# A change to a kernel

A Trainium2 kernel in raw Bass. Each change is traced through the code before it is run; then its result is given, and at the end why.

## The inputs

From the reference program:

~~~python
kernel_name = 'mk_flamingo_gated_d1_seqx_r8_7691e2'
~~~

The reference program's inputs, by name, type and shape:

~~~text
x: float32 [8, 56, 128]
ctx_1024: float32 [8, 1500, 128]
g_xattn: float32 [1]
g_ffn: float32 [1]
L0_xattn_w_q: float32 [128, 128]
L0_xattn_w_k: float32 [128, 128]
L0_xattn_w_v: float32 [128, 128]
L0_xattn_w_o: float32 [128, 128]
L0_ffn_gate_w: float32 [8, 128]
L0_ffn_gate_up_w: float32 [8, 1024, 128]
L0_ffn_down_w: float32 [8, 128, 512]
~~~

## The kernel

This version passes the check below. Parts that the changes do not touch are left out, as marked.

~~~python
from contextlib import ExitStack
import concourse.bass as bass
from concourse import mybir
B, TQ, D = 8, 56, 128
TK = 1500
H, HD = 16, 8
E, F = 8, 512
EPS = 1e-5
SCALE = HD ** -0.5
TOK = B * TQ
NR = 4
RT = TOK // NR
KT = -(-TK // 128)
LAST = TK - 128 * (KT - 1)
KPAD = 128 * KT
NCH = 3
CK = 512
PARTS = [(0, CK), (CK, TK - CK)]
G, GC = 4, 4 * TQ
NP, PC = 8, 2 * TQ
SC = H * TQ
VP = 17
VW = VP * (NP - 1) + 32
HP = NP // 2
MR = 96
# ... lines 26 to 36 stand in the diff
def chunk(n):
    return CK * n, min(CK, TK - CK * n)
def max_product(n, first):
    if first and n < HP:
# ... lines 41 to 44 left out
def flamingo_block(nc, x, ctxT, g_attn, g_ffn, wqT, wkT, wvT, woT, gwT, guT, dnT, out):
    f32, f32r = mybir.dt.float32, mybir.dt.float32r
    ALU, ACT, AX = mybir.AluOpType, mybir.ActivationFunctionType, mybir.AxisListType
    with ExitStack() as stack:
        def sb(name, shape, dt=f32):
            return stack.enter_context(nc.sbuf_tensor(name, shape, dt))
        def pb(name, shape):
            return stack.enter_context(nc.psum_tensor(name, shape, f32))
        def sem(name):
            return stack.enter_context(nc.semaphore(name))
        kx = sb("kx", [128, 4, 2, KPAD], f32r)
        qx = sb("qx", [128, 2, G, GC], f32r)
        q_parts = sb("q_parts", [MR, G, TOK], f32r)
        k_high = sb("k_high", [128, KPAD], f32r)
        k_low = sb("k_low", [128, KPAD], f32r)
# ... lines 60 to 66 stand in the diff
        part_max = sb("part_max", [PC, HP, NCH])
        neg_max = sb("neg_max", [PC, HP])
        neg_max_parts = sb("neg_max_parts", [PC, 2, HP], f32r)
        wq_sb, wk_sb, wv_sb = sb("wq_sb", [D, G, MR]), sb("wk_sb", [D, D]), sb("wv_sb", [D, D])
        wo_sb = sb("wo_sb", [128, 4, D])
        gw_sb = sb("gw_sb", [D, E])
# ... lines 73 to 76 left out
        xnT = sb("xnT", [D, TOK])
# ... lines 78 to 83 left out
        gates = sb("gates", [128, 2])
        tanh_g = sb("tanh_g", [128, 2])
        ident = sb("ident", [128, 128])
# ... lines 87 to 90 left out
        pair_mask = sb("pair_mask", [2 * HP, HP])
        scratch = sb("scratch", [128, 1])
        expert_sel = sb("expert_sel", [16, E, 128], f32r)
        expert_now = sb("expert_now", [16, 2, 128], f32r)
        before = sb("before", [RT, E, E])
# ... lines 96 to 101 left out
        combT = q_parts[0:16, 0, :]
# ... lines 103 to 109 left out
        hact_parts = kx_flat[:, 12 * F:12 * F + 2 * FT * TOK].rearrange("p (j s t) -> p j s t", j=FT, s=2)
        x_high = kx_flat[:, 12 * F + 2 * FT * TOK:12 * F + (2 * FT + 1) * TOK]
        x_low = kx_flat[:, 12 * F + (2 * FT + 1) * TOK:12 * F + (2 * FT + 2) * TOK]
        x_expert_high = k_high[:, 0:2 * TOK].rearrange("p (a t) -> p a t", a=2)
# ... lines 114 to 132 stand in the diff
        ctx_begun = [sem("ctx_begun0"), sem("ctx_begun1")]
        ctx_loaded = [sem("ctx_loaded0"), sem("ctx_loaded1")]
        kx_begun = [sem("kx_begun0"), sem("kx_begun1")]
        kx_loaded = [[sem(f"kx_loaded{u}{g}") for g in range(2)] for u in range(4)]
# ... lines 137 to 139 left out
        q_done, q_high_saved, q_low_saved = map(sem, ("q_done", "q_high_saved", "q_low_saved"))
        k_done, k_saved, k_low_saved = map(sem, ("k_done", "k_saved", "k_low_saved"))
        v_done, v_saved = map(sem, ("v_done", "v_saved"))
        kx_ones, ones_moved, qx_ready = map(sem, ("kx_ones", "ones_moved", "qx_ready"))
        scores_done, exp_done, pv_done = map(sem, ("scores_done", "exp_done", "pv_done"))
        max_done, max_taken = map(sem, ("max_done", "max_taken"))
        nm_step = sem("nm_step")
        o_saved, o_norm_ready = map(sem, ("o_saved", "o_norm_ready"))
        ln_step, tanh_ready = map(sem, ("ln_step", "tanh_ready"))
        wo_done, x1_ready = map(sem, ("wo_done", "x1_ready"))
        logits_done, logits_exp, router_step, comb_ready = map(sem, ("logits_done", "logits_exp", "router_step", "comb_ready"))
        combT_done, combT_saved = map(sem, ("combT_done", "combT_saved"))
# ... lines 152 to 157 left out
        def bc(ap, shape):
            return ap.to_broadcast(shape)
        def nxt(i, par, k):
            return i + (par + k) // 2, (par + k) % 2
        def batch(i, par):
            return 2 * i + par
        def unit(i, par, h):
            return 4 * i + 2 * par + h
        def ring(u, k):
            return RING0 + RING * u + k
        def ahead(i, par, h, k):
            i1, par1 = nxt(i, par, (h + k) // 2)
            return i1, par1, (h + k) % 2
# ... lines 171 to 182 left out
        def move_keys(eng, slot, h, g, part, landed):
            start, size = part
            for row, src in ((0, k_high), (1, k_low), (2, k_high)):
                r = 32 * (2 * h + g)
                eng.dma_start(kx[32 * row:32 * row + 32, slot, g, start:start + size].bitcast(f32),
                              src[r:r + 32, start:start + size].bitcast(f32)).then_inc(landed, 16)
        @block.sync
        def _(sp):
            def move_unit(par, h):
                for g in range(2):
                    move_keys(sp, 2 * par + h, h, g, (0, TK), kx_loaded[2 * par + h][g])
            def ones_rows(slot):
                ones = kx[MR:KR, 0, 0, :].bitcast(f32).unsqueeze(1)
                sp.dma_start(kx[MR:KR, slot, :, :].bitcast(f32), bc(ones, [KR - MR, 2, KPAD])).then_inc(ones_moved, 16)
            sp.dma_start(x_sb[:, :, :], x).then_inc(x_loaded, 16)
            sp.dma_start(wk_sb[:, :], wkT).then_inc(wk_loaded, 16)
            sp.dma_start(ctx_sb[:, 0, 0:CK], ctxT[0][:, 0:CK]).then_inc(ctx_begun[0], 16)
            sp.dma_start(ctx_sb[:, 0, CK:2 * CK], ctxT[0][:, CK:2 * CK]).then_inc(ctx_begun[1], 16)
            sp.dma_start(ctx_sb[:, 0, 2 * CK:TK], ctxT[0][:, 2 * CK:TK]).then_inc(ctx_loaded[0], 16)
            sp.dma_start(ctx_sb[:, 1, 0:TK], ctxT[1]).then_inc(ctx_loaded[1], 16)
            sp.wait_ge(k_low_saved, 1)
            for g in range(2):
                move_keys(sp, 0, 0, g, PARTS[0], kx_begun[g])
            sp.wait_ge(k_low_saved, NCH)
            for g in range(2):
# ... lines 208 to 213 stand in the diff
            sp.wait_ge(v_done, NCH)
            sp.dma_start(ctx_sb[:, 0, 0:TK], ctxT[2]).then_inc(ctx_loaded[0], 16)
            sp.wait_ge(k_low_saved, 2 * NCH)
            move_unit(1, 0)
            move_unit(1, 1)
            def body(i, par, ctx_next=True):
                b = batch(i, par)
                if ctx_next:
# ... lines 222 to 230 stand in the diff
                sp.dma_start(gu_sb[:, e, :], guT[:, e, :]).then_inc(ffn_loaded, 16)
                sp.dma_start(dn_sb[:, e, :, :], dnT[:, e, :, :]).then_inc(ffn_loaded, 16)
            with sp.Fori(0, 2) as i:
# ... lines 234 to 239 left out
            sp.wait_ge(out_ready, NR)
            sp.dma_start(out, out_sb[:, :, :]).then_inc(stored, 16)
            sp.wait_ge(stored, 16)
        @block.gpsimd
        def _(pool):
# ... lines 245 to 278 left out
            def stage(b, par, h):
                block_diagonal(nc.gpsimd, b, par, h).then_inc(qx_ready, 1)
            def k_rest(b, n):
                start, size = chunk(n)
                pool.wait_ge(k_saved, 2 * (NCH * b + n + 1))
                nc.gpsimd.tensor_tensor(k_low[:, start:start + size], k_full[:, start:start + size],
                                        k_high[:, start:start + size].bitcast(f32), ALU.subtract
                                        ).then_inc(k_low_saved, 1)
            pool.wait_ge(mask_ready, 1)
            pool.wait_ge(q_low_saved, G)
# ... lines 289 to 294 left out
            for s in range(2):
                for i in range(2):
                    for j in range(4):
# ... lines 298 to 304 stand in the diff
                nc.gpsimd.tensor_tensor(o_norm[:, i, 2 * h:2 * h + 2, par, :],
                                        o_sb[:, PC * h:PC * h + PC].rearrange(half, s=2),
                                        inv_den[:, PC * h:PC * h + PC].rearrange(half, s=2), ALU.mult
# ... lines 308 to 326 stand in the diff
            def weights_rest(kind, e, par, made):
                pool.wait_ge(weights_high, made)
# ... lines 329 to 331 left out
            def select(e, par):
                nc.gpsimd.tensor_copy(expert_now[:, par, :], expert_sel[:, e, :].bitcast(f32)).then_inc(select_ready, 1)
# ... lines 334 to 343 stand in the diff
            pool.wait_ge(var_ready, 3)
            nc.gpsimd.tensor_tensor(rstd[:, NR - 1:NR], var_eps[:, NR - 1:NR], minus_half[:, NR - 1:NR], ALU.pow
                                    ).then_inc(rstd_ready, 1)
            weights_rest(GATE, 2, 0, len(FIRST_WEIGHTS))
            def expert(i, par, split_gate=True):
                e = batch(i, par)
                pool.wait_ge(up_done, FT * e + 1)
# ... lines 351 to 363 left out
        def _(act):
            act.dma_start(wq_sb[:, :, :], wqT).then_inc(wq_loaded, 16)
            act.dma_start(wv_sb[:, :], wvT).then_inc(wv_loaded, 16)
            act.dma_start(gates[:, 0:1], g_attn.partition_broadcast(128)).then_inc(g_loaded, 16)
# ... lines 368 to 374 stand in the diff
                nc.scalar.activation(k_high[:, start:start + size], bank[:, 0:size], ACT.Copy
                                     ).then_inc(k_saved, 1 if whole else 2)
                if whole:
                    nc.scalar.activation(k_full[:, start:start + size], bank[:, 0:size], ACT.Copy).then_inc(k_saved, 1)
            def keys_moved(i, par):
                for h in range(2):
                    for g in range(2):
                        act.wait_ge(kx_loaded[2 * par + h][g], MOVES * (i + 1))
            def v_copy(b, par, n):
                act.wait_ge(v_done, 3 * b + n + 1)
# ... lines 385 to 399 stand in the diff
                act.wait_ge(q_done, g + 1)
                nc.scalar.activation(q_parts[:, g, :], q_banks[g][0:MR, 0:TOK], ACT.Copy).then_inc(q_high_saved, 1)
            k_copy(0, 0, score_ps[:, 0, :], whole=False)
            act.wait_ge(xT_done, 1)
            nc.scalar.activation(xnT[:, :], misc_ps[:, 0:TOK], ACT.Copy).then_inc(xT_saved, 1)
            k_copy(0, 1, score_ps[:, 1, :], whole=False)
            q_copy(0)
            q_copy(1)
# ... lines 408 to 468 stand in the diff
            nc.scalar.activation(xnT[:, OWN:TOK], xT_ps[:, OWN:TOK], ACT.Copy).then_inc(xT_saved, 1)
# ... lines 470 to 482 stand in the diff
                def next_gelu(j):
                    if gates:
                        gelu(e + 2, par, j)
                for j in range(FT):
                    act.wait_ge(hact_full, FT * e + j + 1)
                    nc.scalar.activation(hact_parts[:, j, 0, :], hact[:, j, :], ACT.Copy).then_inc(hact_high, 1)
# ... lines 489 to 509 left out
        def _(dve):
            ln = [0]
            def layer_norm(src, turn, first, end):
# ... lines 513 to 522 left out
                dve.wait_ge(rstd_ready, turn)
                for r in range(first, end):
                    nc.vector.tensor_scalar(xn[:, r, :], src[:, r, :], mean_var[:, r, 0:1], rstd[:, r:r + 1],
                                            ALU.subtract, ALU.mult).then_inc(xn_ready, 1)
            def attended(turn, first, end):
                for r in range(first, end):
                    dve.wait_ge(wo_done, turn - 1)
                    nc.vector.scalar_tensor_tensor(x1[:, r, :], token_banks[r][0:RT, :], tanh_g[0:RT, 0:1],
                                                   x_sb[:, r, :], ALU.mult, ALU.add).then_inc(x1_ready, 1)
                dve.wait_ge(x1_ready, end)
                layer_norm(x1, turn, first, end)
            def k_rest(b, n, bank):
                start, size = chunk(n)
                dve.wait_ge(k_saved, 2 * (NCH * b + n + 1))
# ... lines 537 to 548 stand in the diff
                dve.wait_ge(nm_step, 3 * v + 1)
                nc.vector.tensor_copy(neg_max_parts[:, 0, :], neg_max[:, :]).then_inc(nm_step, 1)
                dve.wait_ge(nm_step, 3 * v + 2)
# ... lines 552 to 571 stand in the diff
            nc.vector.memset(wo_sb[:, :, :], 0.0).then_inc(wo_cleared, 1)
# ... lines 573 to 577 left out
            def q_rest(g):
                dve.wait_ge(q_high_saved, g + 1)
                low = q_parts[64:MR, g, :]
                nc.vector.tensor_tensor(low, q_banks[g][64:MR, 0:TOK], low.bitcast(f32),
                                        ALU.subtract).then_inc(q_low_saved, 1)
# ... lines 583 to 586 left out
            k_rest(0, 2, score_ps[:, 2, :])
            dve.wait_ge(mask_ready, 1)
            dve.wait_ge(q_low_saved, 2)
            block_diagonal(nc.vector, 0, 0, 0).then_inc(qx_ready, 1)
# ... lines 591 to 617 stand in the diff
                attention(i, 1, 0)
                attention(i, 1, 1)
            attention(3, 0, 0)
# ... lines 621 to 628 stand in the diff
            nc.vector.memset(zeros.bitcast(f32), 0.0).then_inc(zeros_ready, 1)
            steps = [0]
            def serial(ins):
                steps[0] += 1
# ... lines 633 to 639 stand in the diff
            dve.wait_ge(logits_exp, 1)
            serial(nc.vector.tensor_reduce(row8[:, 1, :], pr[:, :, :], AX.X, ALU.add))
            serial(nc.vector.reciprocal(row8[:, 2, :], row8[:, 1, :]))
            serial(nc.vector.tensor_tensor(pr[:, :, :], pr[:, :, :], bc(row8[:, 2, :].unsqueeze(2), big), ALU.mult))
# ... lines 644 to 702 left out
            for r in range(NR):
                dve.wait_ge(yT_done, r + 1)
                nc.vector.scalar_tensor_tensor(out_sb[:, r, :], out_banks[r][0:RT, 0:D], tanh_g[0:RT, 1:2],
                                               x1[:, r, :], ALU.mult, ALU.add).then_inc(out_ready, 1)
        @block.tensor
        def _(pe):
            def k_project(b, par, n, bank):
                start, size = chunk(n)
                nc.tensor.matmul(bank[:, 0:size], wk_sb[:, :], ctx_sb[:, par, start:start + size],
                                 start=True, stop=True).then_inc(k_done, 1)
            def v_project(par, n):
                for k in range(4):
                    t = 4 * n + k
# ... lines 716 to 738 stand in the diff
                if n == 0:
# ... lines 740 to 791 stand in the diff
            pe.wait_ge(consts, 1)
            for r in range(NR):
                pe.wait_ge(xn_ready, r + 1)
                last = nc.tensor.matmul(misc_ps[:, RT * r:RT * r + RT], xn[:, r, :], ident[0:RT, 0:RT],
                                        start=True, stop=True)
            last.then_inc(xT_done, 1)
# ... lines 798 to 806 left out
            pe.wait_ge(ctx_loaded[0], 16)
# ... lines 808 to 811 left out
            v_project(0, 0)
            pe.wait_ge(q_low_saved, 2)
            for n in range(UM):
                if n < HP and n % 2 == 0:
# ... lines 816 to 883 stand in the diff
                        last = nc.tensor.matmul(token_banks[r][0:RT, :], o_norm[:, r, n, :, :].rearrange("p b c -> p (b c)"),
                                                wo_sb[:, n, :], start=(n == 0), stop=(n == 3))
                last.then_inc(wo_done, 1)
            def transpose_tokens(first, end, ready):
                for r in range(first, end):
                    pe.wait_ge(xn_ready, ready + r + 1)
# ... lines 890 to 923 stand in the diff
                nc.tensor.matmul(out, w_high, low, start=False, stop=False, skip_group_check=True)
# ... lines 925 to 927 left out
            def gate(par, j):
                product3(gate_banks[j % 2][:, 0:TOK], *parts(GATE, par, j), x_high, x_low).then_inc(gate_done, 1)
            def spread_weight(e, par):
                pe.wait_ge(select_ready, e + 1)
                nc.tensor.matmul(max_ps[:, par, 0:TOK], expert_now[:, par, :], combT, start=True, stop=True
                                 ).then_inc(bc_done, 1)
            pe.wait_ge(x_split, 1)
            for n in range(2 * FT):
# ... lines 936 to 942 stand in the diff
                if n % FT == 0:
                    pe.wait_ge(weights_low, n // FT + 1)
# ... lines 945 to 947 left out
            pe.wait_ge(combT_saved, 1)
# ... lines 949 to 951 left out
            def expert(i, par, gates=True, more=True):
                e = batch(i, par)
                def up(j):
                    if j >= NB:
                        pe.wait_ge(hact_full, FT * e + j - NB + 1)
                    product3(up_banks[j % NB][:, 0:TOK], *parts(UP, par, j), x_expert_high[:, par, :],
                             x_expert_low[:, par, :]).then_inc(up_done, 1)
                def next_gate(j):
                    if gates:
                        pe.wait_ge(gelu_ready, FT * (e + 2) + j - 1)
# ... lines 962 to 1017 left out
~~~

## The check

Each version is built for the chip and then run in the instruction-level simulator with its race detector on. The run must end, and the outputs must be finite and agree with the reference within bounds. A version can fail by a data race, a semaphore race, a deadlock, NaN or inf, wrong values, a read of memory that it has not written, or a refusal by the build. The simulator fills memory that was never written with NaN and refuses most reads of bytes that still belong to an earlier tile.

## Change 1, to the kernel above

~~~diff
--- before.py
+++ after.py
@@ -26,11 +26,15 @@
 KR = MR + 2 * HP
 MOVES = 16 * 3
 NU = 2 * B
-PAIRS = KT // 2
-TRIOS = KT // 4
+RUN = 4
+RUNS = KT // RUN
+FIRST_EXP = 3
+FIRST_NORM = 3
 UM = NCH * HP
-RING = UM + 2
-RING0 = UM + 6
+AHEAD = UM // 2
+RING = UM + 3
+RING0 = UM + AHEAD + 3
+TAIL = 7
 NB = 3
 FT = F // 128
 OWN = (NR - 1) * RT
@@ -60,7 +64,7 @@
         k_full = sb("k_full", [128, KPAD])
         ctx_sb = sb("ctx_sb", [128, 2, KPAD])
         v_sb = sb("v_sb", [128, 2, KT, VW])
-        probs = sb("probs", [128, 4, 2, SC // 2])
+        probs = sb("probs", [128, 8, GC * 2])
         o_sb = sb("o_sb", [128, 2 * PC])
         o_norm = sb("o_norm", [128, NR, 4, 2, TQ])
         inv_den = sb("inv_den", [128, 2 * PC])
@@ -114,19 +118,19 @@
         x_expert_low = k_low[:, 0:2 * TOK].rearrange("p (a t) -> p a t", a=2)
         zeros = k_high[:, 2 * TOK:2 * TOK + 128]
         x_expert = k_full[:, 0:TOK]
-        hact = probs[:, 0:2, :, :].rearrange("p a b t -> p (a b) t")
+        hact = probs[:, 0:FT, :]
         gelu_sb = v_sb[:, :, :, :].rearrange("k a t c -> k (a t c)")[:, 0:2 * FT * TOK].rearrange(
             "p (a j t) -> p a j t", a=2, j=FT)
         yT = o_flat[:, 2 * TOK:3 * TOK]
-        score_ps = pb("score_ps", [128, 4, 512])
-        max_ps = pb("max_ps", [128, 2, 512])
+        score_ps = pb("score_ps", [128, 3, 512])
+        max_ps = pb("max_ps", [128, 3, 512])
         o_ps = pb("o_ps", [128, 512])
         misc_ps = pb("misc_ps", [128, 512])
-        q_banks = [max_ps[:, 0, :], max_ps[:, 1, :], score_ps[:, 3, :], o_ps[:, :]]
+        q_banks = [max_ps[:, 0, :], max_ps[:, 1, :], max_ps[:, 2, :], o_ps[:, :]]
         token_banks = [misc_ps[:, D * r:D * r + D] for r in range(NR)]
-        xT_ps = max_ps[:, 0, :]
+        xT_ps = max_ps[:, 1, :]
         gate_banks = [score_ps[:, 0, :], score_ps[:, 1, :]]
-        up_banks = [score_ps[:, 2, :], misc_ps[:, :], score_ps[:, 3, :]]
+        up_banks = [score_ps[:, 2, :], misc_ps[:, :], max_ps[:, 2, :]]
         out_banks = gate_banks + up_banks[0:2]
         x_loaded, wo_loaded, ffn_loaded, g_loaded = map(sem, ("x_loaded", "wo_loaded", "ffn_loaded", "g_loaded"))
         wk_loaded, wq_loaded, wv_loaded = map(sem, ("wk_loaded", "wq_loaded", "wv_loaded"))
@@ -208,6 +212,7 @@
                 move_keys(sp, 0, 0, g, PARTS[1], kx_loaded[0][g])
             sp.wait_ge(kx_ones, 1)
             sp.dma_start(kx[MR:KR, 0, 1, :].bitcast(f32), kx[MR:KR, 0, 0, :].bitcast(f32)).then_inc(ones_moved, 16)
+            move_unit(0, 1)
             ones_rows(1)
             ones_rows(2)
             ones_rows(3)
@@ -222,9 +227,9 @@
                     sp.wait_ge(v_done, NCH * (b + 2))
                     sp.dma_start(ctx_sb[:, 1 - par, 0:TK], ctxT[b + 3]).then_inc(ctx_loaded[1 - par], 16)
                 sp.wait_ge(k_low_saved, NCH * (b + 3))
-                sp.wait_ge(scores_done, PAIRS * (2 * b + 1))
+                sp.wait_ge(scores_done, KT * (2 * b + 1))
                 move_unit(par, 0)
-                sp.wait_ge(scores_done, PAIRS * (2 * b + 2))
+                sp.wait_ge(scores_done, KT * (2 * b + 2))
                 move_unit(par, 1)
                 load_expert(b)
             def load_expert(e):
@@ -298,7 +303,7 @@
                         h = 2 * (4 * s + j) + i
                         r = 32 * j + HD * i
                         pool.dma_start(wo_sb[r:r + HD, 2 * s + i, :], woT[HD * h:HD * h + HD, :]).then_inc(wo_loaded, 16)
-            def normalise(i, par, h, turn=RING - 1):
+            def normalise(i, par, h, turn=RING + RUN):
                 u = unit(i, par, h)
                 half = "p (s c) -> p s c"
                 pool.wait_ge(max_taken, ring(u, turn) + 1)
@@ -308,19 +313,19 @@
                                         ).then_inc(o_norm_ready, 1)
             def body(i, par):
                 b = batch(i, par)
-                pool.wait_ge(scores_done, PAIRS * 2 * b + 1)
+                pool.wait_ge(scores_done, KT * 2 * b + 1)
                 stage(b + 1, 1 - par, 1)
                 k_rest(b + 2, 0)
+                pool.wait_ge(scores_done, KT * (2 * b + 1))
+                stage(b + 2, par, 0)
+                k_rest(b + 2, 1)
                 normalise(i, par, 0)
-                k_rest(b + 2, 1)
                 k_rest(b + 2, 2)
-                pool.wait_ge(scores_done, PAIRS * (2 * b + 1))
-                stage(b + 2, par, 0)
                 normalise(i, par, 1)
             with pool.Fori(0, B // 2 - 1) as i:
                 body(i, 0)
                 body(i, 1)
-            pool.wait_ge(scores_done, PAIRS * (NU - 4) + 1)
+            pool.wait_ge(scores_done, KT * (NU - 4) + 1)
             stage(B - 1, 1, 1)
             normalise(3, 0, 0)
             normalise(3, 0, 1)
@@ -334,10 +339,10 @@
             pool.wait_ge(var_ready, 2)
             nc.gpsimd.tensor_tensor(rstd[:, 0:NR - 1], var_eps[:, 0:NR - 1], minus_half[:, 0:NR - 1], ALU.pow
                                     ).then_inc(rstd_ready, 1)
-            normalise(3, 1, 0, 8)
+            normalise(3, 1, 0, TAIL + 1)
             for made, (kind, e) in enumerate(FIRST_WEIGHTS[:-1]):
                 if made == 2:
-                    normalise(3, 1, 1, 9 - RING)
+                    normalise(3, 1, 1, TAIL + 2 - RING)
                 weights_rest(kind, e, e % 2, made + 1)
             pool.wait_ge(select_all, 1)
             select(0, 0)
@@ -368,7 +373,7 @@
             act.dma_start(gates[:, 1:2], g_ffn.partition_broadcast(128)).then_inc(g_loaded, 16)
             act.dma_start(gw_sb[:, :], gwT).then_inc(ffn_loaded, 16)
             act.wait_ge(scratch_ready, 1)
-            nc.scalar.activation(scratch[:, :], scratch[:, :], ACT.Exp).then_inc(exp_done, 1)
+            nc.scalar.activation(scratch[:, :], scratch[:, :], ACT.Exp).then_inc(exp_done, FIRST_EXP)
             def k_copy(b, n, bank, whole=True):
                 start, size = chunk(n)
                 act.wait_ge(k_done, NCH * b + n + 1)
@@ -385,15 +390,14 @@
                 dst = v_sb[:, par, 4 * n:4 * n + 4, 0:VP * NP].rearrange("k t (p c) -> k t p c", p=NP)[:, :, :, 0:16]
                 src = misc_ps[:, :].rearrange("k (t p c) -> k t p c", t=4, p=NP)
                 nc.scalar.activation(dst, src, ACT.Copy).then_inc(v_saved, 1)
-            def exp_pair(i, par, h, k):
-                act.wait_ge(scores_done, PAIRS * unit(i, par, h) + k + 1)
-                slot, bank = (PAIRS * h + k) % 4, 2 * (k % 2)
-                nc.scalar.activation(probs[:, slot, :, :], score_ps[:, bank:bank + 2, 0:SC // 2],
+            def exp_tile(i, par, h, t):
+                act.wait_ge(scores_done, KT * unit(i, par, h) + t + 1)
+                nc.scalar.activation(probs[:, (KT * h + t) % 8, :], score_ps[:, t % 3, 0:SC // 2],
                                      ACT.Exp, scale=SCALE).then_inc(exp_done, 1)
             def o_copy(i, par, h):
                 u = unit(i, par, h)
-                act.wait_ge(o_norm_ready, u + 1)
-                act.wait_ge(pv_done, TRIOS * (u + 1))
+                act.wait_ge(o_norm_ready, u + FIRST_NORM - 1)
+                act.wait_ge(pv_done, RUNS * (u + 1))
                 nc.scalar.activation(o_sb[:, PC * h:PC * h + PC], o_ps[:, PC * h:PC * h + PC], ACT.Copy
                                      ).then_inc(o_saved, 1)
             def q_copy(g):
@@ -408,61 +412,52 @@
             k_copy(0, 2, score_ps[:, 2, :], whole=False)
             q_copy(2)
             q_copy(3)
-            act.wait_ge(k_low_saved, NCH)
-            for g in range(2):
-                move_keys(act, 1, 1, g, (0, TK), kx_loaded[1][g])
-            act.wait_ge(g_loaded, 32)
-            nc.scalar.activation(tanh_g[:, :], gates[:, :], ACT.Tanh).then_inc(tanh_ready, 1)
             act.wait_ge(cleared, 2)
             for n in range(NCH):
                 v_copy(0, 0, n)
+            act.wait_ge(g_loaded, 32)
+            nc.scalar.activation(tanh_g[:, :], gates[:, :], ACT.Tanh).then_inc(tanh_ready, 1)
             keys_moved(0, 0)
-            k_copy(1, 0, score_ps[:, 2, :])
-            k_copy(1, 1, score_ps[:, 3, :])
-            k_copy(1, 2, misc_ps)
-            exp_pair(0, 0, 0, 0)
+            for n in range(NCH):
+                k_copy(1, n, score_ps[:, n, :])
             v_copy(1, 1, 0)
-            def evacuate(i, par, h, n):
-                if h == 0:
-                    v_copy(batch(i, par) + 1, 1 - par, n)
-                    return
-                if n == 0:
-                    keys_moved(*nxt(i, par, 1))
-                k_copy(batch(i, par) + 2, n, misc_ps)
-            def attention(i, par, h, jobs=True, job_next=True, last=False):
-                exp_pair(i, par, h, 1)
-                exp_pair(i, par, h, 2)
-                if jobs:
-                    evacuate(i, par, h, 1)
-                exp_pair(i, par, h, 3)
-                exp_pair(i, par, h, 4)
-                exp_pair(i, par, h, 5)
-                if jobs:
-                    evacuate(i, par, h, 2)
+            def evacuate(i, par, h, c):
+                b = batch(i, par)
+                if h == 0 and c < 2:
+                    v_copy(b + 1, 1 - par, 1 + c)
+                elif h == 1 and c == 2:
+                    act.wait_ge(pv_done, RUNS * (2 * b + 1) + 1)
+                    v_copy(b + 2, par, 0)
+                else:
+                    if h == 0:
+                        keys_moved(*nxt(i, par, 1))
+                    k_copy(b + 2, (c + 1) % NCH, misc_ps)
+            def attention(i, par, h, jobs=(0, 1, 2), last=False):
+                for c in range(RUNS):
+                    for t in range(RUN * c, RUN * c + RUN):
+                        exp_tile(i, par, h, t)
+                    if c in jobs:
+                        evacuate(i, par, h, c)
                 if last:
                     act.wait_ge(xT_done, 2)
                     nc.scalar.activation(xnT[:, 0:OWN], xT_ps[:, 0:OWN], ACT.Copy).then_inc(xT_saved, 1)
                 o_copy(i, par, h)
-                if not last:
-                    exp_pair(*ahead(i, par, h, 1), 0)
-                if job_next:
-                    evacuate(*ahead(i, par, h, 1), 0)
             with act.Fori(0, B // 2 - 1) as i:
                 attention(i, 0, 0)
                 attention(i, 0, 1)
                 attention(i, 1, 0)
                 attention(i, 1, 1)
-            attention(3, 0, 0, job_next=False)
-            attention(3, 0, 1, jobs=False, job_next=False)
-            attention(3, 1, 0, jobs=False, job_next=False)
-            attention(3, 1, 1, jobs=False, job_next=False, last=True)
+            attention(3, 0, 0, jobs=(0, 1))
+            attention(3, 0, 1, jobs=())
+            attention(3, 1, 0, jobs=())
+            attention(3, 1, 1, jobs=(), last=True)
             def weights_copy(kind, e, par):
                 nc.scalar.activation(weight_parts[:, kind, par, 0, :], weights_of(kind, e), ACT.Copy).then_inc(weights_high, 1)
             def gelu(e, par, j):
                 act.wait_ge(gate_done, FT * e + j + 1)
                 nc.scalar.activation(gelu_sb[:, par, j, :], gate_banks[j % 2][:, 0:TOK], ACT.Gelu).then_inc(gelu_ready, 1)
             act.wait_ge(ffn_loaded, 16 * (1 + 2 * E))
-            act.wait_ge(scores_done, PAIRS * NU)
+            act.wait_ge(scores_done, KT * NU)
             for kind, e in FIRST_WEIGHTS[:-1]:
                 weights_copy(kind, e, e % 2)
             act.wait_ge(xT_done, 3)
@@ -470,13 +465,13 @@
             nc.scalar.activation(x_high, xT_ps[:, 0:TOK], ACT.Copy).then_inc(xT_saved, 1)
             act.wait_ge(router_step, 2)
             nc.scalar.activation(pr[:, :, :], logits[:, :, :], ACT.Exp).then_inc(logits_exp, 1)
-            act.wait_ge(pv_done, TRIOS * NU)
+            act.wait_ge(pv_done, RUNS * NU)
             for n in range(2 * FT):
                 if n == FT:
                     weights_copy(GATE, 2, 0)
                 if n == 2 * FT - 2:
                     act.wait_ge(combT_done, 1)
-                    nc.scalar.activation(combT, score_ps[0:16, 3, 0:TOK], ACT.Copy).then_inc(combT_saved, 1)
+                    nc.scalar.activation(combT, max_ps[0:16, 2, 0:TOK], ACT.Copy).then_inc(combT_saved, 1)
                 gelu(n // FT, n // FT, n % FT)
             def expert(i, par, split_gate=True, gates=True, more=True):
                 e = batch(i, par)
@@ -537,12 +532,12 @@
                 nc.vector.tensor_tensor(k_low[:, start:start + size], bank[:, 0:size],
                                         k_high[:, start:start + size].bitcast(f32), ALU.subtract
                                         ).then_inc(k_low_saved, 1)
-            def take_max(turn, bank, n, first=False):
+            def take_max(turn, bank, n, first=False, turns=1):
                 p, c = max_product(n, first)
                 size = chunk(c)[1]
                 dve.wait_ge(max_done, turn + 1)
                 nc.vector.reduce_max(part_max[:, p, c:c + 1], max_ps[0:PC, bank, 0:size],
-                                     AX.X).then_inc(max_taken, 1)
+                                     AX.X).then_inc(max_taken, turns)
             def negate_max(v, taken):
                 dve.wait_ge(max_taken, taken)
                 nc.vector.tensor_reduce(neg_max[:, :], part_max[:, :, :], AX.X, ALU.max, negate=True).then_inc(nm_step, 1)
@@ -552,20 +547,20 @@
                 nc.vector.tensor_tensor(neg_max_parts[:, 1, :], neg_max[:, :], neg_max_parts[:, 0, :].bitcast(f32),
                                         ALU.subtract).then_inc(nm_step, 1)
                 dve.wait_ge(nm_step, 3 * v + 3)
-            def max_rows(turn, bank, par, h):
+            def max_rows(turn, bank, par, h, turns=1):
                 dve.wait_ge(max_done, turn + 1)
                 dst = qx[MR:KR, par, 2 * h:2 * h + 2, :].rearrange("r g (p c) -> r (g p) c", p=2)
                 full = [2 * HP, HP, PC]
                 nc.vector.tensor_tensor(dst, bc(max_ps[0:2 * HP, bank, 0:PC].unsqueeze(1), full),
-                                        bc(pair_mask[:, :].unsqueeze(2), full), ALU.mult).then_inc(max_taken, 1)
-            def invert(i, par, h, turn, bank):
-                u = unit(i, par, h)
-                dve.wait_ge(o_norm_ready, u + 1)
+                                        bc(pair_mask[:, :].unsqueeze(2), full), ALU.mult).then_inc(max_taken, turns)
+            def invert(u, h, turn, bank):
+                dve.wait_ge(o_norm_ready, u + FIRST_NORM - 1)
                 dve.wait_ge(max_done, turn + 1)
                 nc.vector.reciprocal(inv_den[:, PC * h:PC * h + PC], max_ps[:, bank, 0:PC]).then_inc(max_taken, 1)
             nc.vector.memset(scratch[:, :], 0.0).then_inc(scratch_ready, 1)
             nc.vector.memset(ctx_sb[:, 0, TK:KPAD], 0.0).then_inc(o_norm_ready, 1)
-            nc.vector.memset(ctx_sb[:, 1, TK:KPAD], 0.0).then_inc(o_norm_ready, 1)
+            nc.vector.memset(ctx_sb[:, 1, TK:KPAD], 0.0).then_inc(o_norm_ready, FIRST_NORM - 1)
+            nc.vector.memset(o_sb[:, PC:2 * PC], 1.0).then_inc(o_saved, 1)
             values = v_sb[:, :, :, 0:VP * NP].rearrange("k a t (p c) -> k (a t) p c", p=NP)
             nc.vector.memset(values[:, :, :, VP - 1:VP], 1.0).then_inc(cleared, 1)
             nc.vector.memset(v_sb[:, :, :, VP * NP:VW], 1.0).then_inc(cleared, 1)
@@ -591,27 +586,30 @@
             q_rest(2)
             q_rest(3)
             for n in range(UM):
-                take_max(n, n % 2, n, first=True)
+                take_max(n, n % 3, n, first=True)
             negate_max(0, UM)
             take_max(UM, 0, 0)
-            max_rows(UM + 1, 1, 0, 0)
-            for n in range(1, 5):
-                take_max(UM + 1 + n, (n + 1) % 2, n)
+            take_max(UM + 1, 1, 1)
+            max_rows(UM + 2, 2, 0, 0)
+            for n in range(2, AHEAD):
+                take_max(UM + 1 + n, (1 + n) % 3, n, turns=3 if n == AHEAD - 1 else 1)
             nc.vector.tensor_copy(expert_sel[:, :, :], bc(row_mask[:, :].unsqueeze(2), [16, E, 128])).then_inc(select_all, 1)
             def attention(i, par, h, after=True):
                 u = unit(i, par, h)
-                for n in range(5, UM):
-                    take_max(ring(u, n - 5), (n - 5) % 2, n)
-                negate_max(u + 1, ring(u, UM - 5))
+                for n in range(RUN):
+                    take_max(ring(u, n), n % 3, AHEAD + n)
+                invert(u - 1, 1 - h, ring(u, RUN), RUN % 3)
+                for n in (5, 6):
+                    take_max(ring(u, n), n % 3, AHEAD + n - 1)
+                negate_max(u + 1, ring(u, 7))
                 if after:
-                    take_max(ring(u, 7), 1, 0)
-                turn = 8 if after else 7
-                max_rows(ring(u, turn), turn % 2, *ahead(i, par, h, 1)[1:])
-                if after:
-                    for n in range(1, 5):
-                        take_max(ring(u, 8 + n), n % 2, n)
-                turn = RING - 1 if after else 8
-                invert(i, par, h, ring(u, turn), turn % 2)
+                    for n in (7, 8):
+                        take_max(ring(u, n), n % 3, n - 7)
+                    max_rows(ring(u, 9), 0, *ahead(i, par, h, 1)[1:], turns=2)
+                    for n in range(11, RING):
+                        take_max(ring(u, n), n % 3, n - 9)
+                else:
+                    max_rows(ring(u, TAIL), TAIL % 3, *ahead(i, par, h, 1)[1:])
             with dve.Fori(0, B // 2 - 1) as i:
                 attention(i, 0, 0)
                 attention(i, 0, 1)
@@ -621,8 +619,9 @@
             attention(3, 0, 1)
             attention(3, 1, 0, after=False)
             dve.wait_ge(tanh_ready, 1)
+            invert(NU - 2, 0, ring(NU - 2, TAIL + 1), (TAIL + 1) % 3)
             attended(2, 0, NR - 1)
-            invert(3, 1, 1, ring(NU - 2, 9), 1)
+            invert(NU - 1, 1, ring(NU - 2, TAIL + 2), (TAIL + 2) % 3)
             attended(3, NR - 1, NR)
             dve.wait_ge(xT_saved, 4)
             nc.vector.tensor_tensor(x_low, xnT[:, :], x_high.bitcast(f32), ALU.subtract).then_inc(x_split, 1)
@@ -633,7 +632,7 @@
                 ins.then_inc(router_step, 1)
                 dve.wait_ge(router_step, steps[0])
             dve.wait_ge(logits_done, NR)
-            raw = max_ps[0:RT, 1, 0:NR * E].rearrange("t (r e) -> t r e", r=NR)
+            raw = max_ps[0:RT, 2, 0:NR * E].rearrange("t (r e) -> t r e", r=NR)
             big = [RT, NR, E]
             serial(nc.vector.reduce_max(row8[:, 0, :], raw, AX.X))
             serial(nc.vector.tensor_tensor(logits[:, :, :], raw, bc(row8[:, 0, :].unsqueeze(2), big), ALU.subtract))
@@ -716,23 +715,19 @@
                     last = nc.tensor.matmul(misc_ps[:, 128 * k:128 * k + 128], ctx_sb[:, par, 128 * t:128 * t + 128],
                                             wv_sb[:, :], start=True, stop=True)
                 last.then_inc(v_done, 1)
-            def scores(i, par, h, k, rows=0):
-                u = unit(i, par, h)
-                if k == 0:
+            def scores(i, par, h, t, rows=0):
+                if t == 0:
                     pe.wait_ge(max_taken, rows)
-                for t in (2 * k, 2 * k + 1):
-                    m = 128 if t < KT - 1 else LAST
-                    for g in range(2):
-                        last = nc.tensor.matmul(score_ps[0:m, t % 4, GC * g:GC * g + GC],
-                                                kx[0:KR, 2 * par + h, g, 128 * t:128 * t + m],
-                                                qx[0:KR, par, 2 * h + g, :], start=True, stop=True)
+                pe.wait_ge(exp_done, KT * unit(i, par, h) + t + FIRST_EXP - 2)
+                m = 128 if t < KT - 1 else LAST
+                for g in range(2):
+                    last = nc.tensor.matmul(score_ps[0:m, t % 3, GC * g:GC * g + GC],
+                                            kx[0:KR, 2 * par + h, g, 128 * t:128 * t + m],
+                                            qx[0:KR, par, 2 * h + g, :], start=True, stop=True)
                 last.then_inc(scores_done, 1)
-            def scores_next(i, par, h, k):
-                pe.wait_ge(exp_done, PAIRS * unit(i, par, h) + k)
-                scores(i, par, h, k)
             def next_bank(turn):
-                pe.wait_ge(max_taken, turn - 1)
-            def max_scores(i, par, h, n, turn, bank, first=False):
+                pe.wait_ge(max_taken, turn - 2)
+            def max_scores(i, par, h, n, turn, bank, first=False, turns=1):
                 v, slot = unit(i, par, h), 2 * par + h
                 p, c = max_product(n, first)
                 start, size = chunk(c)
@@ -740,52 +735,51 @@
                     pe.wait_ge(qx_ready, v + 1)
                 if not first and n % 6 == 0:
                     pe.wait_ge(kx_loaded[slot][n // 6], MOVES * (i + 1))
-                if not first or n >= 2:
+                if not first or n >= 3:
                     next_bank(turn)
                 nc.tensor.matmul(max_ps[0:PC, bank, 0:size], qx[0:MR, par, 2 * h + p // 2, PC * (p % 2):PC * (p % 2) + PC],
                                  kx[0:MR, slot, p // 2, start:start + size], start=True, stop=True
-                                 ).then_inc(max_done, 1)
+                                 ).then_inc(max_done, turns)
             def attend(i, par, h, q):
                 u = unit(i, par, h)
                 if q == 0 and h == 0:
                     pe.wait_ge(v_saved, NCH * (batch(i, par) + 1))
-                pe.wait_ge(exp_done, PAIRS * u + 2 * q + 3)
-                for t in range(4 * q, 4 * q + 4):
+                pe.wait_ge(exp_done, KT * u + RUN * (q + 1) + FIRST_EXP)
+                for t in range(RUN * q, RUN * q + RUN):
                     m = 128 if t < KT - 1 else LAST
                     for j in range(HP):
                         p = HP * h + j
                         last = nc.tensor.matmul(o_ps[32 * j:32 * j + 32, PC * h:PC * h + PC],
                                                 v_sb[0:m, par, t, VP * p:VP * p + 32],
-                                                probs[0:m, (PAIRS * h + t // 2) % 4, t % 2, PC * j:PC * j + PC],
+                                                probs[0:m, (KT * h + t) % 8, PC * j:PC * j + PC],
                                                 start=(t == 0), stop=(t == KT - 1), skip_group_check=True)
                 last.then_inc(pv_done, 1)
-            def transpose_max(v, turn, bank):
+            def transpose_max(v, turn, bank, turns=1):
                 pe.wait_ge(nm_step, 3 * (v + 1))
                 next_bank(turn)
                 nc.tensor.matmul(max_ps[0:2 * HP, bank, 0:PC],
                                  neg_max_parts[:, :, :].bitcast(f32).rearrange("t a p -> t (a p)"),
-                                 ident[0:PC, 0:PC], start=True, stop=True).then_inc(max_done, 1)
-            def denominators(i, par, h, turn, bank):
-                u = unit(i, par, h)
-                pe.wait_ge(o_saved, u + 1)
+                                 ident[0:PC, 0:PC], start=True, stop=True).then_inc(max_done, turns)
+            def denominators(u, h, turn, bank):
+                pe.wait_ge(o_saved, u + 2)
                 next_bank(turn)
                 nc.tensor.matmul(max_ps[:, bank, 0:PC], den_sel[:, :], o_sb[:, PC * h:PC * h + PC], start=True, stop=True
                                  ).then_inc(max_done, 1)
-            def project(i, par, h, n):
+            def project(i, par, h, c):
                 b = batch(i, par)
-                if h == 0:
-                    if n == 0:
-                        pe.wait_ge(k_saved, 2 * NCH * (b + 2))
+                if h == 0 and c < 2:
+                    pe.wait_ge(v_saved, NCH * (b + 1) + 1 + c)
+                    v_project(1 - par, 1 + c)
+                elif h == 1 and c == 2:
+                    pe.wait_ge(k_saved, 2 * NCH * (b + 3))
+                    v_project(par, 0)
+                else:
+                    if h == 0:
+                        pe.wait_ge(ctx_loaded[par], 16 * (i + 2))
+                        pe.wait_ge(v_saved, NCH * (b + 2))
                     else:
-                        pe.wait_ge(v_saved, NCH * (b + 1) + n)
-                    v_project(1 - par, n)
-                    return
-                if n == 0:
-                    pe.wait_ge(ctx_loaded[par], 16 * (i + 2))
-                    pe.wait_ge(v_saved, NCH * (b + 2))
-                else:
-                    pe.wait_ge(k_saved, 2 * (NCH * (b + 2) + n))
-                k_project(b + 2, par, n, misc_ps)
+                        pe.wait_ge(k_saved, 2 * (NCH * (b + 2) + 1 + c))
+                    k_project(b + 2, par, (c + 1) % NCH, misc_ps)
             pe.wait_ge(wk_loaded, 16)
             pe.wait_ge(ctx_begun[0], 16)
             k_project(0, 0, 0, score_ps[:, 0, :])
@@ -816,68 +810,66 @@
                     pe.wait_ge(kx_begun[n // 2], MOVES)
                 if n >= HP and n % 4 == 0:
                     pe.wait_ge(kx_loaded[0][n // 8], MOVES)
-                max_scores(0, 0, 0, n, n, n % 2, first=True)
-                if n in (2, 4):
-                    pe.wait_ge(v_saved, n // 2)
-                    v_project(0, n // 2)
-                if n in (7, 8, 9):
-                    if n == 7:
+                max_scores(0, 0, 0, n, n, n % 3, first=True)
+                if n in (5, 7):
+                    pe.wait_ge(v_saved, (n - 3) // 2)
+                    v_project(0, (n - 3) // 2)
+                if n >= 9:
+                    if n == 9:
                         pe.wait_ge(ctx_loaded[1], 16)
                         pe.wait_ge(k_low_saved, NCH)
-                        pe.wait_ge(q_low_saved, G)
-                    if n == 9:
-                        pe.wait_ge(v_saved, NCH)
-                    k_project(1, 1, n - 7, [score_ps[:, 2, :], score_ps[:, 3, :], misc_ps][n - 7])
+                    k_project(1, 1, n - 9, score_ps[:, n - 9, :])
+            pe.wait_ge(q_low_saved, G)
             max_scores(0, 0, 1, 0, UM, 0)
-            transpose_max(0, UM + 1, 1)
-            max_scores(0, 0, 1, 1, UM + 2, 0)
-            max_scores(0, 0, 1, 2, UM + 3, 1)
+            max_scores(0, 0, 1, 1, UM + 1, 1)
+            pe.wait_ge(v_saved, NCH)
+            v_project(1, 0)
+            transpose_max(0, UM + 2, 2)
+            for n in range(2, AHEAD):
+                max_scores(0, 0, 1, n, UM + 1 + n, (1 + n) % 3, turns=3 if n == AHEAD - 1 else 1)
+            pe.wait_ge(k_saved, 4 * NCH)
             pe.wait_ge(ones_moved, 64)
-            scores(0, 0, 0, 0, UM + 2)
-            max_scores(0, 0, 1, 3, UM + 4, 0)
-            project(0, 0, 0, 0)
-            max_scores(0, 0, 1, 4, UM + 5, 1)
-            def attention(i, par, h, jobs=True, job_next=True, after=True, middle=None):
+            def attention(i, par, h, rows, jobs=(0, 1, 2), after=True):
                 u = unit(i, par, h)
                 u1, u2 = ahead(i, par, h, 1), ahead(i, par, h, 2)
-                def next_max(n):
-                    max_scores(*u1, n, ring(u, n - 5), (n - 5) % 2)
-                def later_max(n):
-                    turn = 7 if n == 0 else 8 + n
+                def next_max(n, turn):
+                    max_scores(*u1, n, ring(u, turn), turn % 3)
+                def later_max(n, turn):
                     if after:
-                        max_scores(*u2, n, ring(u, turn), turn % 2)
-                scores_next(i, par, h, 1)
-                next_max(5)
-                scores_next(i, par, h, 2)
-                next_max(6)
-                if jobs:
-                    project(i, par, h, 1)
-                next_max(7)
-                scores_next(i, par, h, 3)
-                next_max(8)
+                        max_scores(*u2, n, ring(u, turn), turn % 3)
+                def job(c):
+                    if c in jobs:
+                        project(i, par, h, c)
+                scores(i, par, h, 0, rows)
+                next_max(6, 0)
+                scores(i, par, h, 1)
+                next_max(7, 1)
+                scores(i, par, h, 2)
+                next_max(8, 2)
+                scores(i, par, h, 3)
+                next_max(9, 3)
+                denominators(u - 1, 1 - h, ring(u, RUN), RUN % 3)
+                job(0)
                 attend(i, par, h, 0)
-                next_max(9)
-                scores_next(i, par, h, 4)
-                next_max(10)
+                scores(i, par, h, 4)
+                next_max(10, 5)
+                scores(i, par, h, 5)
+                next_max(11, 6)
+                scores(i, par, h, 6)
+                later_max(0, 7)
+                scores(i, par, h, 7)
+                later_max(1, 8)
+                job(1)
+                if after:
+                    transpose_max(u + 1, ring(u, 9), 0, turns=2)
+                else:
+                    transpose_max(u + 1, ring(u, TAIL), TAIL % 3)
                 attend(i, par, h, 1)
-                next_max(11)
-                scores_next(i, par, h, 5)
-                later_max(0)
-                if jobs:
-                    project(i, par, h, 2)
-                turn = 8 if after else 7
-                transpose_max(u + 1, ring(u, turn), turn % 2)
-                later_max(1)
+                for t in range(2 * RUN, KT):
+                    scores(i, par, h, t)
+                    later_max(t - 6, t + 3)
+                job(2)
                 attend(i, par, h, 2)
-                later_max(2)
-                pe.wait_ge(exp_done, PAIRS * u + PAIRS)
-                scores(*u1, 0, ring(u, turn) + 1)
-                later_max(3)
-                if job_next:
-                    project(*u1, 0)
-                later_max(4)
-                turn = RING - 1 if after else 8
-                denominators(i, par, h, ring(u, turn), turn % 2)
             def project_out(first, end):
                 for r in range(first, end):
                     for n in range(4):
@@ -890,34 +882,37 @@
                     last = nc.tensor.matmul(xT_ps[:, RT * r:RT * r + RT], xn[:, r, :], ident[0:RT, 0:RT],
                                             start=True, stop=True)
                 last.then_inc(xT_done, 1)
+            def rows_of(i, par, h):
+                return ring(unit(i, par, h) - 1, 9) + 1
             with pe.Fori(0, B // 2 - 1) as i:
-                attention(i, 0, 0)
-                attention(i, 0, 1)
-                attention(i, 1, 0)
-                attention(i, 1, 1)
-            attention(3, 0, 0, job_next=False)
-            attention(3, 0, 1, jobs=False, job_next=False)
+                for par in range(2):
+                    for h in range(2):
+                        attention(i, par, h, rows_of(i, par, h))
+            attention(3, 0, 0, rows_of(3, 0, 0), jobs=(0, 1))
+            attention(3, 0, 1, rows_of(3, 0, 1), jobs=())
             pe.wait_ge(v_saved, NCH * B)
             pe.wait_ge(wo_loaded, 16 * H)
-            pe.wait_ge(o_norm_ready, 2 + 2 * (B - 2))
+            pe.wait_ge(o_norm_ready, FIRST_NORM + 2 * (B - 2))
             project_out(0, NR - 1)
-            attention(3, 1, 0, jobs=False, job_next=False, after=False)
-            for k in range(1, PAIRS):
-                scores_next(3, 1, 1, k)
-                if k == 3:
-                    attend(3, 1, 1, 0)
-            pe.wait_ge(max_taken, ring(NU - 2, 9))
-            transpose_tokens(0, NR - 1, NR)
-            attend(3, 1, 1, 1)
+            attention(3, 1, 0, rows_of(3, 1, 0), jobs=(), after=False)
+            for t in range(RUN):
+                scores(3, 1, 1, t, ring(NU - 2, TAIL) + 1)
+            denominators(NU - 2, 0, ring(NU - 2, TAIL + 1), (TAIL + 1) % 3)
+            attend(3, 1, 1, 0)
+            for t in range(RUN, KT):
+                scores(3, 1, 1, t)
+                if t == 2 * RUN - 1:
+                    transpose_tokens(0, NR - 1, NR)
+                    attend(3, 1, 1, 1)
             attend(3, 1, 1, 2)
-            denominators(3, 1, 1, ring(NU - 2, 9), 1)
-            pe.wait_ge(o_norm_ready, 2 + NU)
+            denominators(NU - 1, 1, ring(NU - 2, TAIL + 2), (TAIL + 2) % 3)
+            pe.wait_ge(o_norm_ready, FIRST_NORM + NU)
             project_out(NR - 1, NR)
             transpose_tokens(NR - 1, NR, NR)
             pe.wait_ge(xT_saved, 3)
             pe.wait_ge(ffn_loaded, 16 * (1 + 2 * E))
             for r in range(NR):
-                nc.tensor.matmul(max_ps[0:RT, 1, E * r:E * r + E], xnT[:, RT * r:RT * r + RT], gw_sb[:, :],
+                nc.tensor.matmul(max_ps[0:RT, 2, E * r:E * r + E], xnT[:, RT * r:RT * r + RT], gw_sb[:, :],
                                  start=True, stop=True).then_inc(logits_done, 1)
             def product3(out, w_high, w_low, high, low, start=True, stop=True):
                 nc.tensor.matmul(out, w_high, high, start=start, stop=False, skip_group_check=True)
@@ -936,7 +931,7 @@
                 if n == 2 * FT - 2:
                     pe.wait_ge(comb_ready, 1)
                     for r in range(NR):
-                        last = nc.tensor.matmul(score_ps[0:16, 3, RT * r:RT * r + RT],
+                        last = nc.tensor.matmul(max_ps[0:16, 2, RT * r:RT * r + RT],
                                                 comb_parts[:, r, :, :].bitcast(f32).rearrange("t a e -> t (a e)"),
                                                 ident[0:RT, 0:RT], start=True, stop=True)
                     last.then_inc(combT_done, 1)
~~~

### Trace

1. Hunks in diff order.
 - Constants: RUN=4, RUNS=3, UM=12, AHEAD=6, RING=15, RING0=21, TAIL=7, FIRST_EXP=3, FIRST_NORM=3.
 - `probs` becomes eight slots of 448. `hact` is a view of four of them.
 - PSUM: `score_ps` goes from 4 to 3 banks and `max_ps` from 2 to 3. `q_banks[2]` moves from `score_ps[:, 3, :]` to `max_ps[:, 2, :]`. `xT_ps`, `up_banks[2]`, the logits and combT move as well.
 - SP: `move_unit(0, 1)` comes over from ACT; scores_done counts KT per unit.
 - Pool: order of stage, k_rest and normalise; the new turn numbers.
 - ACT: per-tile exp, new evacuate jobs, first exp_done of 3, o_copy thresholds.
 - DVE: three-bank turns, invert of the previous unit, `o_sb` memset into o_saved, multi-turn increments.
 - PE: per-tile scores, `next_bank` waits turn - 2, `if not first or n >= 3`, new prologue, attention and tail.

2. Space. PSUM has 3 + 3 + 1 + 1 = 8 banks of 2 KiB, which fills it exactly. `probs` was 4·2·448 fp32 and is now 8·448 fp32, the same 14336 bytes per partition, so SBUF does not grow.

3. Do the exp counters protect three score banks? After tile k of the stream exp_done is 3 + k + 1. Scores t waits `KT * unit + t + FIRST_EXP - 2`, which is t + 1: t=0 needs 1, t=3 needs 4 (tile 0 read), t=11 needs 12 (tile 8 read). Bank t%3 is therefore free. `attend` q=0 waits 4+3=7, so tiles 0 to 3 are stored. Closed.

4. Are probs slots overwritten early? Tile 8 takes slot 0, last held by tile 0. Its exp waits for scores 8, which PE issues after attend 0 and attend 1, and the Trainium skill's TensorE page has matmuls complete in program order. Unit 1 tile 0 takes slot 12%8=4, read in unit 0's attend 1. Unit 1 tile 4 takes slot 0, read in attend 2. Both reads precede the scores that release the exp.

5. Ring turns. Prologue turns 0 to 11 use n%3, then 12, 13 and 14 (transpose) use banks 0, 1, 2, and n=2..5 take turns 15 to 18 on banks 0, 1, 2, 0. The last has turns=3, giving 21 = RING0. Steady: 0 to 3, invert at 4, 5 to 8, transpose at 9 on bank 0 counted twice, and 11 to 14. PE's `later_max(t - 6, t + 3)` gives n=2..5 at 11..14, matching `take_max(ring(u, n), n % 3, n - 9)`. Turn 11 on bank 2 waits for turn 8, the previous user; turn 12 on bank 0 waits for turns 0 to 9. These agree.

6. Row wait at u=0: rows_of gives 21 - 15 + 9 + 1 = 16, after max_rows (turn 14) and take 15, both already issued by PE. Does the false unit -1 hang? `denominators` waits o_saved of 1, given by the memset of `o_sb[:, PC:2 * PC]`. `invert(-1)` waits o_norm_ready of 1, which the ctx memset gives. o_copy(2) waits 4, that is 3 plus normalise of unit 0. No cycle there.

7. The first products of the prologue. Which banks may n = 0, 1, 2 write without next_bank? `if not first or n >= 3:` skips it for all three, so n=2 writes `max_ps[0:PC, 2, 0:512]` without waiting on max_taken. The old guard was n >= 2, and bank 2 did not exist in `max_ps`.
 What did bank 2 hold just before? `q_banks[2]` is `max_ps[:, 2, :]`. ACT reads it in `q_copy(2)`: `q_banks[g][0:MR, 0:TOK]`. DVE reads it in `q_rest(2)`: `q_banks[g][64:MR, 0:TOK]`.

8. What orders those reads before the n=2 matmul? The waits on PE up to it are `pe.wait_ge(q_low_saved, 2)`, qx_ready of 1 at n=0, `kx_begun[0]` at n=0 and `kx_begun[1]` at n=2. Each traced:
 - q_low_saved of 2 is met by q_rest(0) and q_rest(1) only; q_rest(2) would bring 3.
 - qx_ready of 1 comes from `block_diagonal(nc.vector, 0, 0, 0).then_inc(qx_ready, 1)`, which stands before `q_rest(2)` in the DVE stream and itself waits only for q_low_saved of 2. Pool's stages come after `pool.wait_ge(q_low_saved, G)`, so they are not needed to meet it.
 - kx_begun[1] comes from SP moves released by `sp.wait_ge(k_low_saved, 1)`, one chunk's low part, with no tie to group 2 of the queries.
 - DVE's `k_rest(0, 2, ...)` precedes block_diagonal and waits for ACT's chunk 2 copy; ACT issues that before `q_copy(2)`, so it does not order q_copy(2) either.

9. Could a later wait close it? `pe.wait_ge(q_low_saved, G)` now stands after the whole n loop. At n=3 next_bank waits max_taken of 1, and DVE takes that maximum after q_rest(2) and q_rest(3), but n=2 is already issued. So nothing orders the matmul's write of bank 2, partitions 0 to 111 and columns 0 to 511, after q_rest(2)'s read of partitions 64 to 95, columns 0 to 447. The bytes overlap. The PSUM page of the Trainium skill also makes a TensorE write and a VectorE access in one bank and quadrant a collision. Loss of the values would spoil q_parts group 2 low.

10. Is it also reachable in time? After block_diagonal completes, DVE goes to q_rest(2) while PE needs two matmuls, n=0 and n=1, before n=2. The windows are close, if the keys have moved by then. An unordered pair does not need an actual overlap to be a race. Lines 583 to 586 and the body of block_diagonal are left out, but q_rest(2) is printed after the increment that releases PE.

11. Other prologue places. n=0 and n=1 use banks 0 and 1, read by q_rest(0) and q_rest(1), covered by q_low_saved of 2. `k_project(1, 1, n - 9, score_ps[:, n - 9, :])` follows k_low_saved of 3, so batch 0's banks are read. Scores 0 follow `pe.wait_ge(k_saved, 4 * NCH)`, 12, after both copies of the three chunks. `o_ps` as q_banks[3] is first rewritten by attend, after q_low_saved of G. These hold; bank 2 is the only one whose wait was lost.

12. Weighing. Counters, ring and slots balance and no deadlock appears. The one fault is early: the n=2 maximum product into max_ps bank 2 is unordered with q_rest(2) and q_copy(2). The forecast is a data race reported on that bank, ahead of any comparison of values.

Verdict before the run: it fails with a data race (chance of passing: 8 in 100).

### Result

The version failed with a data race.

~~~text
PsumBankConflict: PSUM bank conflict (core 0): PE WRITE(max_ps) and the earlier Activation READ(max_ps) both use PSUM bank 5, partitions 0-31, and nothing orders them: the earlier instruction is Activation instruction #13 and engine PE is only synchronized with Activation instructions through #12.
Prior Instruction I-674 : ACT Activation wait:S[q_done]>=3 out=[dt.float32r@q_parts_set+896:[[1792, 96], [1, 448]]] in=[dt.float32@max_ps_set+1024:[[1536, 96], [1, 448]], 0, 1, 0] func=ActivationFunctionType.Copy  update:S[q_high_saved]++1
Current Instruction I-2126 :  PE Matmult wait:S[kx_begun1]>=48 out=[dt.float32@max_ps_set+1024:[[1536, 112], [1, 512]]] in=[dt.float32r@kx_set+1536:[[12288, 96], [1, 512]], dt.float32r@qx_set+224:[[1792, 96], [1, 112]]] start_tensor_calc=True stop_tensor_calc=True tile_size=(128, 128) tile_position=(0, 0)  update:S[max_done]++1
~~~

## Trying a fix

Steps 7 to 9 found this fault. The message names its `q_copy(2)` side: I-674, waiting for `q_done` of 3, reads `max_ps` at +1024, bank 2 of that tensor; I-2126 is product n=2. PE needs `q_low_saved` of 3, which covers both readers.

~~~diff
--- before.py
+++ after.py
@@ -811,4 +811,6 @@
                 if n >= HP and n % 4 == 0:
                     pe.wait_ge(kx_loaded[0][n // 8], MOVES)
+                if n == 2:
+                    pe.wait_ge(q_low_saved, 3)
                 max_scores(0, 0, 0, n, n, n % 3, first=True)
                 if n in (5, 7):
~~~

`q_low_saved` of 3 follows `q_rest(2)`, which itself waits for `q_copy(2)`, so both reads precede product n=2. DVE reaches `q_rest(2)` without needing any maximum product, so no cycle should appear; the group 2 projection likely stands before the loop. Counts and space stay unchanged. The remaining risk is a later fault that this one hid, such as the early denominators product against left-out setup of `den_sel`. The printed counters balance, so passing is likelier. Chance of passing: 80 in 100.

The patched version passed the check.

The pass confirms that the added wait orders product n=2 after both reads; the patched version was not run on a chip. It cures the fault without undoing the change, and gives up only the overlap of n=2 with query group 2's copy and low part. The forecast rested on left-out lines for the group 2 projection and the setup of `den_sel`; the pass bears it out only as a whole. No other printed place needs the same mend.

## Why change 1 failed

The deciding rule is the check's: two engines' accesses to one PSUM bank and the same partitions need an order between them, whether or not they meet in time.

Before the change `q_banks[2]` was `score_ps[:, 3, :]`, first rewritten by `k_project` at n=8, after the wait for `q_low_saved` of G at n=7.

The Trainium skill's PSUM page makes a TensorE write that meets another engine's read in one bank and quadrant a hardware collision with wrong reads, so on a chip `q_copy(2)` or `q_rest(2)` could take wrong values if the accesses meet (not run).

The trace in hindsight. Step 8 decided it: it listed PE's waits before n=2 and found that `q_low_saved` of 2 and `qx_ready` of 1 reach neither `q_copy(2)` nor `q_rest(2)`. Step 9 worked through the DVE read, while the check reported the Activation read, which steps 8 and 12 also named, so the cause is the same.

One detail of step 8 is too narrow: before `block_diagonal` DVE waits not only for `q_low_saved` of 2 but also for `mask_ready` of 1, and its list of PE waits leaves out earlier printed ones such as `ctx_loaded[0]`. None of these is tied to `q_copy(2)`, so the finding stands.

The patched version leaves the counters of steps 3 to 6 unchanged, and its pass bears out their balance in the simulator. Steps 8 and 10 used `block_diagonal`, whose body is left out, but relied only on its printed place and increment.

To carry over. When a PSUM alias moves to another bank or a first-use guard is relaxed, list every other engine's earlier accesses to that bank on the same partitions and check that the waits before its first rewrite cover them, not merely a lower count of the same semaphore.
